# A change to a kernel

A Trainium2 kernel in raw Bass. Each change is traced through the code before it is run; then its result is given, and at the end why.

## The inputs

From the reference program:

~~~python
kernel_name = 'mk_recurrent_d1_jaxref_r8_937da6'
~~~

The reference program's inputs, by name, type and shape:

~~~text
L0_attn_x: float32 [8, 1024, 128]
L0_attn_x_proj_w: float32 [64, 128]
L0_attn_dt_proj_w: float32 [128, 32]
L0_attn_dt_proj_b: float32 [128]
L0_attn_A_log: float32 [128, 16]
L0_attn_D: float32 [128]
L0_attn_x_proj_b_w: float32 [64, 128]
L0_attn_dt_proj_b_w: float32 [128, 32]
L0_attn_dt_proj_b_b: float32 [128]
L0_attn_A_b_log: float32 [128, 16]
L0_attn_D_b: float32 [128]
L0_ffn_k0: bool [256, 512]
L0_ffn_k1: bool [512, 512]
L0_ffn_k2: bool [512, 128]
L0_ffn_s0: float32 []
L0_ffn_s1: float32 []
L0_ffn_s2: float32 []
~~~

## The kernel

This version passes the check below. Parts that the changes do not touch are left out, as marked.

~~~python
from contextlib import ExitStack
import concourse.bass as bass
from concourse import mybir
F32 = mybir.dt.float32
F32R = mybir.dt.float32r
U8 = mybir.dt.uint8
ALU = mybir.AluOpType
ACT = mybir.ActivationFunctionType
AX = mybir.AxisListType
P = 128
BANK = 512
EPS = 1e-5
EXP_AND_LN = "natural_log_exp_and_others"
LOG_SLACK = 7e-8
def after(eng, sem, count):
    if isinstance(count, int) and count <= 0:
        return
    eng.wait_ge(sem, count)
def build_scan_and_gate(nc, x, x_proj, dt_proj, dt_bias, A_log, D_skip, k0, k1, k2, scales, out):
    NB, L, D = x.shape
    S = A_log[0].shape[1]
    R = dt_proj[0].shape[1]
    F = k0.shape[1]
    CH = P // S
    GROUPS = D // CH
    UNITS = 2 * GROUPS
    HALVES = L // BANK
    TILES = L // P
    TH = TILES // HALVES
    FM = F // P
# ... lines 31 to 46 stand in the diff
        (0, (13,), "net0", 1, 1), (0, (14,), "net0", 0, 1), (0, (15,), "net0", 2, 1), (0, (16,), "net0", 3, 1),
        (1, (17,), "turn", 0, 0), (1, (17,), "turn", 0, 1), (1, (18,), "delta", 0, 0), (1, (18,), "delta", 0, 1),
        (1, (20,), "B", 0, 0), (1, (20,), "B", 0, 1), (0, (21, 21, 21, 21), "net1", 0, 1),
# ... lines 50 to 52 left out
        (1, (31,), "net0", 2, 0), (1, (U + 1,), "net0", 3, 0), (1, (U + 2,), "delta", 1, 0),
        (1, (U + 2,), "delta", 1, 1), (1, (U + 3, U + 3, U + 3, U + 4), "net1", 0, 0), (1, (U + 4,), "B", 1, 0),
# ... lines 55 to 64 stand in the diff
    end = [step for step in body if step[0] == 0]
    SETUP = 3
    FIRST_CONSTANTS = 27
    with ExitStack() as ctx:
        def sb(name, shape, dt=F32):
            return ctx.enter_context(nc.sbuf_tensor(name, shape, dt))
# ... lines 71 to 82 stand in the diff
        dtT = sb("dtT", [R, 2, D])
        w_delta = sb("w_delta", [D, 2, D])
        w_B = sb("w_B", [D, 2, P])
        w_C = sb("w_C", [D, 2, P])
        neg_A = sb("neg_A", [P, 2, GROUPS])
        a_nat = sb("a_nat", [GROUPS, 2, P])
        a_sc = sb("a_sc", [GROUPS, 2, P])
        a_in = sb("a_in", [P, 2, GROUPS])
        bias_dt = sb("bias_dt", [D, 2])
        skips = sb("skips", [D, 3])
        s_in = sb("s_in", [P, 3])
        s_net = sb("s_net", [P, 3])
        eps = sb("eps", [P, 1])
        x_in = sb("x_in", [P, TILES, D])
        x_res = sb("x_res", [P, TILES, D])
        xnT = sb("xnT", [D, L])
        stats = sb("stats", [P, TILES, 6])
        moments = sb("moments", [P, TILES, 2])
        rough = sb("rough", [P, TILES])
# ... lines 102 to 110 stand in the diff
        delta = sb("delta", [D, L])
# ... lines 112 to 120 stand in the diff
        ch = sb("ch", [P, NCG, L])
        k_in = ch[:, NCG - 1, :].bitcast(U8)
        k1_in = k_in[:, 0:FM * F].rearrange("p (t n) -> p t n", n=F)
        k0_in = k_in[:, FM * F:(FM + 2) * F].rearrange("p (t n) -> p t n", n=F)
        k2_in = k_in[:, (FM + 2) * F:(FM + 2) * F + FM * D].rearrange("p (t n) -> p t n", n=D)
        decay = ctx.enter_context(nc.psum_tensor("decay", [P, HALVES, BANK], F32))
        u_rep = ctx.enter_context(nc.psum_tensor("u_rep", [P, L], F32))
        y = ctx.enter_context(nc.psum_tensor("y", [P, L], F32))
        work = [ctx.enter_context(nc.psum_tensor(f"work{n}", [P, BANK], F32)) for n in range(2)]
        proj_loaded = sem("proj_loaded")
        small_loaded = sem("small_loaded")
        nets_loaded = sem("nets_loaded")
        x_loaded = sem("x_loaded")
# ... lines 134 to 146 stand in the diff
        setup_taken = [sem(f"setup_taken{n}") for n in range(2)]
        moments_ready = sem("moments_ready")
        stats_ready = sem("stats_ready")
        log_var_ready = sem("log_var_ready")
        rough_ready = sem("rough_ready")
        newton_step = sem("newton_step")
# ... lines 153 to 157 left out
        slope_ready = sem("slope_ready")
        small_ready = sem("small_ready")
# ... lines 160 to 180 stand in the diff
        gated_ready = sem("gated_ready")
        out_ready = sem("out_ready")
        def cols(half):
            return slice(half * BANK, (half + 1) * BANK)
        def steps(s, k):
            half = k if s < GROUPS else HALVES - 1 - k
            return half, slice(half * BANK, (half + 1) * BANK)
        def taken(i, ahead, units, step, arg, half):
            b = i + ahead
            if step in ("net0", "net1"):
                return (h1_ready if step == "net0" else h2_ready), FM * (HALVES * b + half) + arg + 1
# ... lines 192 to 194 left out
        class Section:
# ... lines 196 to 202 left out
            def results(self, unit, i):
                for p, (ahead, units, step, arg, half) in enumerate(self.steps):
                    if units[-1] == unit:
                        n = self.first + p
                        yield i + ahead, step, arg, half, n % 2, n // 2 + i * (self.per_batch // 2)
        assert len(body) % 2 == 0
        opening = Section(start, SETUP)
        looped = Section(body, SETUP + len(start), len(body))
        closing = Section(end, SETUP + len(start) + (NB - 1) * len(body))
        block = ctx.enter_context(nc.Block())
        @block.sync
        def _(sp):
            def load_x(b):
                after(sp, xnT_ready, HALVES * b)
                sp.dma_start(x_in[:], x[b].rearrange("(j p) d -> p j d", p=P)).then_inc(x_loaded, 16)
# ... lines 218 to 229 stand in the diff
            def spread_delta(b, s):
                n = UNITS * b + s
                d, g = s // GROUPS, group(s % GROUPS)
                if s % GROUPS == 0:
                    after(sp, delta_stored, 16 * (2 * b + d + 1))
                else:
                    after(sp, a_ready[HALVES - 1], n - ND + (2 if s % GROUPS == GROUPS - 1 else 1))
                sp.dma_start(d_rep[:, s % ND, :],
                             delta_rows[d, g * CH:(g + 1) * CH, :].unsqueeze(0).to_broadcast([S, CH, L]))\
# ... lines 239 to 245 left out
            for d in range(2):
                sp.dma_start(xp_sb[:, d, :], x_proj[d]).then_inc(proj_loaded, 16)
                sp.dma_start(dt_sb[:, d, :], dt_proj[d]).then_inc(proj_loaded, 16)
                sp.dma_start(a_nat[:, d, :], A_log[d].rearrange("(g c) s -> g (c s)", c=CH)).then_inc(proj_loaded, 16)
            for d in range(2):
                sp.dma_start(bias_dt[:, d:d + 1], dt_bias[d].rearrange("(p a) -> p a", a=1)).then_inc(small_loaded, 16)
                sp.dma_start(skips[:, d:d + 1], D_skip[d].rearrange("(p a) -> p a", a=1)).then_inc(small_loaded, 16)
            for n in range(3):
                sp.dma_start(s_in[:, n:n + 1], scales[n].partition_broadcast(P)).then_inc(small_loaded, 16)
            sp.dma_start(k0_in, k0.rearrange("(t p) n -> p t n", p=P)).then_inc(nets_loaded, 16)
            sp.dma_start(k1_in, k1.rearrange("(t p) n -> p t n", p=P)).then_inc(nets_loaded, 16)
            sp.dma_start(k2_in, k2.rearrange("(t p) n -> p t n", p=P)).then_inc(nets_loaded, 16)
            def units(i, now=True, following=True, more=True):
                for s in range(LEAD, UNITS + LEAD):
# ... lines 260 to 277 stand in the diff
            with sp.Fori(0, NB - 2) as i:
                units(i)
            units(NB - 2, more=False)
            units(NB - 1, following=False)
            sp.wait_ge(moved, 16 * (1 + HALVES) * NB)
        @block.gpsimd
        def _(pool):
            pool.memset(ident[:], 0.0).then_inc(ident_zero, 1)
# ... lines 286 to 312 stand in the diff
                after(pool, summed, UNITS // QUADS * b + (s - NCG) // QUADS + 1)
                if s % GROUPS == 0:
                    after(pool, C_ready, HALVES * (2 * b + s // GROUPS + 1))
                pool.tensor_tensor(ch[:, s % NCG, :], h[:, s % NH, :], C_rep[s // GROUPS][:], ALU.mult)\
                    .then_inc(ch_ready, 1)
            def units(i, first, last, now=True, following=True):
# ... lines 319 to 330 stand in the diff
                        small_log1p(2 * (i + 1) + 1)
                    if s == AT["softplus_1"] and following:
                        softplus(i + 1, 1)
            units(-1, LEAD, UNITS + LEAD, now=False)
            with pool.Fori(0, NB - 1) as i:
                units(i, LEAD, UNITS + LEAD)
            units(NB - 1, LEAD, UNITS + 1, following=False)
        @block.scalar
        def _(act):
            act.preload_act_table_set(EXP_AND_LN)
            def finish_constants():
# ... lines 342 to 344 left out
                act.mul(neg_A[:], neg_A[:], -1.0).then_inc(act_step, 1)
                act.mul(s_net[:, 0:1], s_in[:, 0:1], 4.0).then_inc(act_step, 1)
# ... lines 347 to 355 stand in the diff
                after(act, d_rep_loaded[s % ND], 16 * (UNITS // ND * b + s // ND + 1))
                after(act, scanned[k], n)
                act.activation(decay[:, k, :], d_rep[:, s % ND, steps(s, k)[1]], ACT.Exp,
                               scale=neg_A[:, s // GROUPS, g:g + 1])\
                    .then_inc(a_ready[k], 1)
            def evacuate(b, step, arg, half, bank, use):
                after(act, work_full[bank], use + 1)
                src = work[bank]
                if step == "turn":
                    after(act, u_ready, 2 * b)
# ... lines 366 to 373 stand in the diff
                        .then_inc(z_taken, 1)
                elif step == "B":
                    act.copy(B_rep[arg][:, cols(half)], src[:]).then_inc(B_ready, 1)
# ... lines 377 to 386 stand in the diff
                after(act, net_out, HALVES * (b + 1))
                act.activation(gate[:], gate[:], ACT.Silu, scale=s_net[:, 2:3]).then_inc(gate_ready, 1)
                act.preload_act_table_set(EXP_AND_LN)
            def rough_rstd(b):
                after(act, moments_ready, b + 1)
                act.activation(rough[:], moments[:, :, 1], ACT.Ln, bias=eps[:, 0:1]).then_inc(log_var_ready, 1)
                after(act, log_var_ready, b + 1)
                act.activation(rough[:], rough[:], ACT.Exp, scale=-0.5).then_inc(rough_ready, 1)
            def normalise(b):
                after(act, newton_step, 4 * (b + 1))
                for j in range(TILES):
                    last = act.activation(x_in[:, j, :], x_in[:, j, :], ACT.Identity, scale=rstd[:, j:j + 1],
                                          bias=shift[:, j:j + 1])
                last.then_inc(xn_ready, 1)
            def exp_of(phase):
                after(act, z_taken, HALVES * (phase + 1))
                act.activation(ez[:], ez[:], ACT.Exp, scale=-1.0).then_inc(e_ready, 1)
                after(act, e_ready, phase + 1)
                after(act, log1p_ready, phase)
                act.activation(small[:], ez[:], ACT.Identity, scale=-0.5, bias=1.0).then_inc(slope_ready, 1)
            def log_of(b, d):
# ... lines 408 to 417 stand in the diff
                        decay_half(*((i, s - 1) if s <= UNITS else (i + 1, s - 1 - UNITS)), 1)
                    if (now and s < UNITS) or (following and s >= UNITS):
                        decay_half(*((i, s) if s < UNITS else (i + 1, s - UNITS)), 0)
                    for b, step, arg, half, bank, use in sec.results(s, i):
                        if step != "store":
                            evacuate(b, step, arg, half, bank, use)
                    if s == AT["silu"] and now:
                        silu(i)
                    if s == AT["rough_rstd"] and following:
                        rough_rstd(i + 1)
                        if not now:
                            act.wait_ge(small_loaded, 16 * 7)
                    if s == AT["normalise"] and following and now:
                        normalise(i + 1)
                    if s == AT["exp_0"] and following:
                        exp_of(2 * (i + 1))
                    if s == AT["log_0"] and following:
# ... lines 435 to 448 stand in the diff
            units(NB - 1, closing, LEAD, UNITS + LEAD, following=False)
        @block.vector
        def _(dve):
            dve.memset(eps[:], EPS).then_inc(dve_step, 1)
            dve.wait_ge(proj_loaded, 16 * 6)
            for d in range(2):
                last = dve.tensor_copy(a_sc[:, d, :].rearrange("g (s c) -> g s c", c=CH),
                                       a_nat[:, d, :].rearrange("g (c s) -> g s c", s=S))
            last.then_inc(a_ordered, 1)
            def statistics(b):
                after(dve, x_loaded, 16 * (b + 1))
                for j in range(TILES):
                    last = dve.bn_stats(stats[:, j, :], x_in[:, j, :])
                last.then_inc(stats_ready, 1)
            def aggregate():
# ... lines 464 to 482 stand in the diff
                    for w, at in ((w_B, R), (w_C, R + S)):
                        src = work[0][:, d * (R + 2 * S) + at:d * (R + 2 * S) + at + S]
                        last = dve.tensor_copy(w[:, d, :].rearrange("p (s c) -> p s c", c=CH),
                                               src.unsqueeze(2).to_broadcast([D, S, CH]))
                last.then_inc(setup_taken[0], 1)
                dve.wait_ge(work_full[1], 1)
                dve.tensor_copy(a_in[:].rearrange("p d g -> p (d g)"), work[1][:, 2 * D:2 * D + 2 * GROUPS])
                dve.tensor_copy(dtT[:].rearrange("r d m -> r (d m)"), work[1][0:R, 0:2 * D])\
                    .then_inc(setup_taken[1], 1)
            def normalise_first():
                dve.wait_ge(newton_step, 4)
                for j in range(TILES):
                    last = dve.tensor_scalar(x_in[:, j, :], x_in[:, j, :], rstd[:, j:j + 1], shift[:, j:j + 1],
                                             ALU.mult, ALU.add)
                last.then_inc(xn_ready, 1)
            def finish_weights():
                dve.wait_ge(work_full[0], 2)
                dve.tensor_copy(w_delta[:].rearrange("r d m -> r (d m)"), work[0][:, 0:2 * D])\
                    .then_inc(setup_taken[0], 1)
                dve.wait_ge(nets_loaded, 16 * 3)
                dve.tensor_tensor(w0[:], k0_in[:, 0, :], k0_in[:, 1, :], ALU.subtract).then_inc(dve_step, 1)
                dve.tensor_scalar(w1[:], k1_in, 2.0, -1.0, ALU.mult, ALU.add).then_inc(dve_step, 1)
                dve.tensor_scalar(w2[:], k2_in, 2.0, -1.0, ALU.mult, ALU.add).then_inc(dve_step, 1)
                dve.wait_ge(small_loaded, 16 * 7)
                dve.tensor_tensor(skips[:, 2:3], skips[:, 0:1], skips[:, 1:2], ALU.add).then_inc(dve_step, 1)
                dve.wait_ge(ident_ready, 1)
                dve.wait_ge(dve_step, 5)
                dve.tensor_scalar(skip_diag[:], ident[:], skips[:, 2:3], None, ALU.mult).then_inc(dve_step, 1)
                dve.tensor_reduce(gather_at[:], ident[:].rearrange("p (s c) -> p c s", c=CH), AX.X, ALU.add)\
                    .then_inc(gather_summed, 1)
                dve.wait_ge(gather_zero, 1)
                dve.wait_ge(gather_summed, 1)
                for r in range(PER_Q):
                    last = dve.tensor_copy(gather[:, r, r * CH:(r + 1) * CH], gather_at[:])
                last.then_inc(gather_ready, 1)
            def first_softplus():
                dve.wait_ge(slope_ready, 1)
                dve.tensor_tensor(small[:], small[:], ez[:], ALU.mult).then_inc(small_ready, 1)
                log1p(0, 0)
                dve.wait_ge(log1p_ready, 1)
                dve.tensor_tensor(delta[:], delta[:], pos[:], ALU.add).then_inc(delta_ready, 1)
            def log1p(b, d):
                after(dve, ln_ready, 2 * b + d + 1)
                after(dve, small_ready, 2 * b + d + 1)
                dve.scalar_tensor_tensor(out=delta[:], in0=delta[:], scalar=-LOG_SLACK, in1=small[:],
                                         op0=ALU.add, op1=ALU.max).then_inc(log1p_ready, 1)
# ... lines 529 to 541 stand in the diff
                dve.tensor_tensor(h[:, s % NH, :], u_rep[:], B_rep[s // GROUPS][:], ALU.mult).then_inc(bx_ready, 1)
            def scan(b, s, k):
                n = UNITS * b + s
                half, t = steps(s, k)
                into = h[:, s % NH, t]
                a = decay[:, k, :]
                if s >= GROUPS:
                    into, a = h[:, s % NH, (half + 1) * BANK - 1:(half * BANK or None) and half * BANK - 1:-1], \
# ... lines 550 to 567 stand in the diff
                dve.tensor_tensor(gate[:], y[:], gate[:], ALU.mult).then_inc(gated_ready, 1)
            def add_residual(b, half, bank, use):
                after(dve, work_full[bank], use + 1)
                after(dve, moved, 16 * (1 + HALVES) * b + 16)
                dve.tensor_tensor(x_res[:, half * TH:(half + 1) * TH, :],
                                  work[bank][:].rearrange("p (j d) -> p j d", d=D),
                                  x_res[:, half * TH:(half + 1) * TH, :], ALU.add).then_inc(out_ready, 1)
            def units(i, sec, first, last, now=True, following=True):
                for s in range(first, last):
# ... lines 577 to 583 stand in the diff
                    if (now and s < UNITS) or (following and s >= UNITS):
                        scan(*((i, s) if s < UNITS else (i + 1, s - UNITS)), 0)
                    if s == AT["statistics"] and following:
                        statistics(i + 1)
                    if s == AT["aggregate"] and following:
# ... lines 589 to 599 stand in the diff
                        else:
# ... lines 601 to 618 stand in the diff
                        if step == "store":
                            add_residual(b, half, bank, use)
            units(-1, opening, LEAD, UNITS + LEAD, now=False)
            with dve.Fori(0, NB - 1) as i:
                units(i, looped, LEAD, UNITS + LEAD)
            units(NB - 1, closing, LEAD, UNITS + LEAD, following=False)
        @block.tensor
        def _(pe):
            pe.wait_ge(proj_loaded, 16 * 6)
            pe.wait_ge(ident_ready, 1)
            pe.wait_ge(a_ordered, 1)
            W = R + 2 * S
            for d in range(2):
                last = pe.transpose(work[0][:, d * W:(d + 1) * W], xp_sb[:, d, :], ident[0:W, 0:W])
            last.then_inc(work_full[0], 1)
            for d in range(2):
                last = pe.transpose(work[1][0:R, d * D:(d + 1) * D], dt_sb[:, d, :], ident[:])
            for d in range(2):
                last = pe.transpose(work[1][:, 2 * D + d * GROUPS:2 * D + (d + 1) * GROUPS],
                                    a_sc[:, d, :], ident[0:GROUPS, 0:GROUPS])
            last.then_inc(work_full[1], 1)
            pe.wait_ge(setup_taken[0], 1)
            pe.wait_ge(setup_taken[1], 1)
            for d in range(2):
# ... lines 643 to 659 stand in the diff
                n = UNITS * b + s
                after(pe, ch_ready, n + 1)
                for half in range(HALVES):
                    for q in range(QUADS):
                        last = pe.matmul(y[q * Q:(q + 1) * Q, cols(half)], gather[:, (s % GROUPS) // QUADS, :],
                                         ch[:, (s - QUADS + 1 + q) % NCG, cols(half)], start=False,
                                         stop=(s == UNITS - 1), skip_group_check=True)
                last.then_inc(summed, 1)
# ... lines 668 to 679 left out
            def background(b, step, arg, half, bank, t):
                dst = work[bank]
                if step == "turn":
                    if half == 0:
                        after(pe, xn_ready, b + 1)
                    for j in range(TH):
                        last = pe.transpose(dst[:, j * P:(j + 1) * P], x_in[:, half * TH + j, :], ident[:])
                elif step in ("delta", "B", "C"):
                    if step == "delta" and arg == 0 and half == 0:
                        after(pe, xnT_ready, HALVES * (b + 1))
                    w = {"delta": w_delta, "B": w_B, "C": w_C}[step]
                    last = pe.matmul(dst[:], w[:, arg, :], xnT[:, cols(half)], start=True, stop=True)
                elif step == "net0":
# ... lines 693 to 710 stand in the diff
                    after(pe, gated_ready, b + 1)
                    for j in range(TH):
                        at = (half * TH + j) * P
                        last = pe.transpose(dst[:, j * P:(j + 1) * P], gate[:, at:at + P], ident[:])
# ... lines 715 to 721 stand in the diff
                    if s == AT["skip_term"] and following:
# ... lines 723 to 729 stand in the diff
                            bank_free(sec, i, p)
                        background(b, step, arg, half, bank, t)
            units(-1, opening, LEAD, UNITS + LEAD, now=False)
            with pe.Fori(0, NB - 1) as i:
                units(i, looped, LEAD, UNITS + LEAD)
            units(NB - 1, closing, LEAD, UNITS + LEAD, following=False)
# ... lines 736 to 761 left out
~~~

## The check

Each version is built for the chip and then run in the instruction-level simulator with its race detector on. The run must end, and the outputs must be finite and agree with the reference within bounds. A version can fail by a data race, a semaphore race, a deadlock, NaN or inf, wrong values, a read of memory that it has not written, or a refusal by the build. The simulator fills memory that was never written with NaN and refuses most reads of bytes that still belong to an earlier tile.

## Change 1, to the kernel above

~~~diff
--- before.py
+++ after.py
@@ -31,16 +31,25 @@
     QUADS = 4
     Q = P // QUADS
     PER_Q = GROUPS // QUADS
-    NH = 4
+    NH = 8
     NCG = 8
     ND = 4
     AHEAD = 2
-    GPSIMD_TILES = (3, 2)
+    NU = 2
+    U_AHEAD = 5
+    SHARE = 4
+    BX_AHEAD = 3
     LEAD = 9
     assert D == P and F == BANK and HALVES == 2 and GROUPS == 16
-    assert NB > 2 and UNITS % NCG == 0 and UNITS % NH == 0
+    assert NB > 2 and UNITS % NCG == 0 and UNITS % NH == 0 and QUADS == SHARE
     def group(k):
         return PER_Q * (k % QUADS) + k // QUADS
+    def on_gpsimd(s):
+        return s % SHARE == SHARE - 1
+    def by_vector(b, s):
+        return (UNITS - UNITS // SHARE) * b + s - s // SHARE
+    def by_gpsimd(b, s):
+        return UNITS // SHARE * b + s // SHARE
     U = UNITS
     body = [
         (0, (9, 9, 9, 10), "net1", 2, 0), (0, (10, 10, 10, 10), "net1", 3, 0), (0, (11, 11, 12, 12), "net2", 0, 0),
@@ -55,10 +64,10 @@
         (1, (U + 5,), "B", 1, 1), (1, (U + 5, U + 5, U + 5, U + 5), "net1", 1, 0), (0, (U + 6,), "store", 0, 0),
         (0, (U + 6,), "store", 0, 1), (1, (U + 8,), "C", 1, 0), (1, (U + 8,), "C", 1, 1)]
     AT = dict(
-        u_1=9, statistics=9, high_u_1=10, low_u_1=11, aggregate=11, rough_rstd=12,
-        inverse=13, normalise=14, low_h1_half1_gpsimd=15, low_h1_half1_vector=18, exp_0=19, small_0=20, log_0=22,
-        log1p_0=23, softplus_0=23, u_0=26, high_u_0=28, low_u_0=28, silu=30,
-        low_h1_half0_gpsimd=U, low_h1_half0_vector=U + 2, exp_1=U + 3, small_1=U + 3, log_1=U + 5, log1p_1=U + 6,
+        u_1=9, statistics=9, aggregate=11, rough_rstd=12,
+        inverse=13, normalise=14, exp_0=19, small_0=20, log_0=22,
+        log1p_0=23, softplus_0=23, u_0=26, silu=30,
+        exp_1=U + 3, small_1=U + 3, log_1=U + 5, log1p_1=U + 6,
         softplus_1=U + 6, skip_term=U + 6, gate_y=U + 3)
     start = [(1, tuple(min(u, UNITS - 2) for u in units) if step == "net0" else units, step, arg, half)
              for ahead, units, step, arg, half in body if ahead == 1]
@@ -71,12 +80,12 @@
         def sem(name):
             return ctx.enter_context(nc.semaphore(name))
         ident = sb("ident", [P, P])
-        spread = sb("spread", [P, GROUPS // 2, P], F32R)
+        spread = sb("spread", [P, PER_Q, P])
         gather = sb("gather", [P, PER_Q, Q])
         gather_at = sb("gather_at", [P, CH])
         skip_diag = sb("skip_diag", [P, P])
         w0 = sb("w0", [P, F])
-        w1 = sb("w1", [P, FM, F], F32R)
+        w1 = sb("w1", [P, FM, F])
         w2 = sb("w2", [P, FM, D])
         xp_sb = sb("xp_sb", [R + 2 * S, 2, D])
         dt_sb = sb("dt_sb", [D, 2, R])
@@ -102,9 +111,8 @@
         newton = sb("newton", [P, TILES])
         rstd = sb("rstd", [P, TILES])
         shift = sb("shift", [P, TILES])
-        h1_lo = sb("h1_lo", [P, FM, BANK], F32R)
-        h1_hi = sb("h1_hi", [P, FM, BANK], F32R)
-        hidden = sb("hidden", [P, FM, BANK])
+        h1 = sb("h1", [P, FM, BANK])
+        h2 = sb("h2", [P, FM, BANK])
         gate = sb("gate", [D, L])
         ez = sb("ez", [D, L])
         small = sb("small", [D, L])
@@ -112,9 +120,9 @@
         delta_rows = nc.dram_tensor("delta_rows", [2, D, L], F32).ap()
         d_rep = sb("d_rep", [P, ND, L])
         pos = sb("pos", [D, L])
-        u_hi = sb("u_hi", [D, L], F32R)
-        u_lo = sb("u_lo", [D, L], F32R)
-        stack = [sb(f"u_stack{d}", [P, 2, L], F32R) for d in range(2)]
+        u = sb("u", [D, 2, L])
+        u_rows = nc.dram_tensor("u_rows", [2, P // QUADS, L], F32).ap()
+        u_sb = sb("u_sb", [P, NU, L])
         B_rep = [sb(f"B_rep{d}", [P, L]) for d in range(2)]
         C_rep = [sb(f"C_rep{d}", [P, L]) for d in range(2)]
         h = sb("h", [P, NH, L])
@@ -134,13 +142,11 @@
         moved = sem("moved")
         ident_zero = sem("ident_zero")
         ident_ready = sem("ident_ready")
-        spread_zero = sem("spread_zero")
         spread_built = sem("spread_built")
         a_ordered = sem("a_ordered")
         gather_zero = sem("gather_zero")
         gather_summed = sem("gather_summed")
         gather_ready = sem("gather_ready")
-        const_ready = sem("const_ready")
         dve_step = sem("dve_step")
         act_step = sem("act_step")
         work_full = [sem(f"work_full{n}") for n in range(2)]
@@ -160,21 +166,20 @@
         log1p_ready = sem("log1p_ready")
         delta_ready = sem("delta_ready")
         u_ready = sem("u_ready")
-        u_hi_ready = sem("u_hi_ready")
-        u_lo_ready = sem("u_lo_ready")
-        u_stacked = sem("u_stacked")
+        u_stored = sem("u_stored")
+        u_sb_loaded = [sem(f"u_sb_loaded{n}") for n in range(NU)]
         delta_stored = sem("delta_stored")
         d_rep_loaded = [sem(f"d_rep_loaded{n}") for n in range(ND)]
         B_ready = sem("B_ready")
         C_ready = sem("C_ready")
         h1_ready = sem("h1_ready")
-        h1_lo_ready = [sem("h1_lo_ready_pool"), sem("h1_lo_ready_dve")]
         h2_ready = sem("h2_ready")
         net_out = sem("net_out")
         gate_ready = sem("gate_ready")
         a_ready = [sem(f"a_ready{n}") for n in range(HALVES)]
         u_rep_ready = sem("u_rep_ready")
         bx_ready = sem("bx_ready")
+        bx_gpsimd_ready = sem("bx_gpsimd_ready")
         scanned = [sem(f"scanned{n}") for n in range(HALVES)]
         ch_ready = sem("ch_ready")
         summed = sem("summed")
@@ -218,12 +223,20 @@
             def load_residual(b):
                 after(sp, moved, 16 * (1 + HALVES) * b)
                 sp.dma_start(x_res[:], x[b].rearrange("(j p) d -> p j d", p=P)).then_inc(moved, 16)
-            def stack_u(b, d):
-                for place, part, ready in ((0, u_hi, u_hi_ready), (P // 2, u_lo, u_lo_ready)):
-                    after(sp, ready, 2 * b + d + 1)
-                    for t in range(2):
-                        sp.dma_start(stack[d][place:place + P // 2, t, :].bitcast(F32),
-                                     part[t * P // 2:(t + 1) * P // 2, :].bitcast(F32)).then_inc(u_stacked, 16)
+            def store_u(b, d):
+                after(sp, u_ready, 2 * b + d + 1)
+                sp.dma_start(u_rows[d], u[P - P // QUADS:P, d, :]).then_inc(u_stored, 16)
+            def spread_u(b, s):
+                n = by_gpsimd(b, s)
+                d, r = s // GROUPS, s % GROUPS // QUADS
+                if r == 0:
+                    after(sp, u_stored, 16 * (2 * b + d + 1))
+                else:
+                    after(sp, bx_gpsimd_ready, n - NU + (2 if r == PER_Q - 1 else 1))
+                slot = s // SHARE % NU
+                sp.dma_start(u_sb[:, slot, :],
+                             u_rows[d, r * CH:(r + 1) * CH, :].unsqueeze(0).to_broadcast([S, CH, L]))\
+                    .then_inc(u_sb_loaded[slot], 16)
             def store_delta(b, d):
                 after(sp, delta_ready, 2 * b + d + 1)
                 sp.dma_start(delta_rows[d], delta[:]).then_inc(delta_stored, 16)
@@ -260,18 +273,21 @@
                     m = s + AHEAD
                     if (now and m < UNITS) or (following and m >= UNITS):
                         spread_delta(*((i, m) if m < UNITS else (i + 1, m - UNITS)))
+                    m = s + U_AHEAD
+                    if on_gpsimd(m) and ((now and m < UNITS) or (following and m >= UNITS)):
+                        spread_u(*((i, m) if m < UNITS else (i + 1, m - UNITS)))
                     if s == AT["u_1"] and now:
                         store_delta(i, 1)
-                    if s == AT["low_u_1"] + 1 and now:
-                        stack_u(i, 1)
-                    if s == AT["low_u_1"] + 2 and now:
+                    if s == AT["u_1"] + 2 and now:
+                        store_u(i, 1)
+                    if s == AT["u_1"] + 3 and now:
                         load_residual(i)
                     if s == AT["normalise"] + 6 and following and more:
                         load_x(i + 2)
                     if s == AT["u_0"] and following:
                         store_delta(i + 1, 0)
-                    if s == AT["low_u_0"] + 1 and following:
-                        stack_u(i + 1, 0)
+                    if s == AT["u_0"] + 1 and following:
+                        store_u(i + 1, 0)
                     if s == UNITS + 7 and now:
                         store(i)
             units(-1, now=False)
@@ -286,27 +302,41 @@
             pool.wait_ge(ident_zero, 1)
             pool.affine_select(out=ident[:], in_=ident[:], compare_op=ALU.not_equal, fill=1.0, base=0,
                                pattern=[[-1, P]], channel_multiplier=1).then_inc(ident_ready, 1)
-            flat = ch[:, 0, :]
-            pool.memset(flat, 0.0).then_inc(spread_zero, 1)
-            for n in range(2):
-                pool.wait_ge(spread_zero, n + 1)
-                pool.affine_select(out=flat.rearrange("p (g s c) -> p g s c", g=GROUPS // 2, s=S),
-                                   in_=flat.rearrange("p (g s c) -> p g s c", g=GROUPS // 2, s=S),
-                                   compare_op=ALU.not_equal, fill=1.0, base=-n * P // 2,
-                                   pattern=[[-CH, GROUPS // 2], [0, S], [-1, CH]],
-                                   channel_multiplier=1).then_inc(spread_built if n else spread_zero, 1)
+            pool.wait_ge(ident_ready, 1)
+            for q in range(QUADS):
+                rows = slice(q * Q, (q + 1) * Q)
+                for r in range(PER_Q):
+                    at = q * Q + r * CH
+                    last = pool.tensor_copy(spread[rows, r, :].rearrange("k (s c) -> k s c", c=CH),
+                                            ident[rows, at:at + CH].unsqueeze(1).to_broadcast([Q, S, CH]))
+            last.then_inc(spread_built, 1)
             pool.memset(gather[:], 0.0).then_inc(gather_zero, 1)
+            def inverse(b):
+                after(pool, rough_ready, b + 1)
+                pool.scalar_tensor_tensor(out=newton[:], in0=moments[:, :, 1], scalar=EPS, in1=rough[:],
+                                         op0=ALU.add, op1=ALU.mult).then_inc(newton_step, 1)
+                after(pool, newton_step, 4 * b + 1)
+                pool.scalar_tensor_tensor(out=newton[:], in0=newton[:], scalar=-0.5, in1=rough[:],
+                                         op0=ALU.mult, op1=ALU.mult).then_inc(newton_step, 1)
+                after(pool, newton_step, 4 * b + 2)
+                pool.scalar_tensor_tensor(out=rstd[:], in0=newton[:], scalar=1.5, in1=rough[:],
+                                         op0=ALU.add, op1=ALU.mult).then_inc(newton_step, 1)
+                after(pool, newton_step, 4 * b + 3)
+                pool.scalar_tensor_tensor(out=shift[:], in0=moments[:, :, 0], scalar=-1.0, in1=rstd[:],
+                                         op0=ALU.mult, op1=ALU.mult).then_inc(newton_step, 1)
             def small_log1p(phase):
                 after(pool, slope_ready, phase + 1)
                 pool.tensor_tensor(small[:], small[:], ez[:], ALU.mult).then_inc(small_ready, 1)
-            def low_h1(b, half):
-                tiles = slice(0, GPSIMD_TILES[half])
-                after(pool, h1_ready, FM * (HALVES * b + half) + GPSIMD_TILES[half])
-                pool.tensor_tensor(h1_lo[:, tiles, :], hidden[:, tiles, :], h1_hi[:, tiles, :].bitcast(F32),
-                                   ALU.subtract).then_inc(h1_lo_ready[0], 1)
             def softplus(b, d):
                 after(pool, log1p_ready, 2 * b + d + 1)
                 pool.tensor_tensor(delta[:], delta[:], pos[:], ALU.add).then_inc(delta_ready, 1)
+            def input_term(b, s):
+                after(pool, u_sb_loaded[s // SHARE % NU], 16 * (UNITS // SHARE // NU * b + s // SHARE // NU + 1))
+                if s % GROUPS == SHARE - 1:
+                    after(pool, B_ready, HALVES * (2 * b + s // GROUPS + 1))
+                after(pool, ch_ready, UNITS * b + s - NH + 1)
+                pool.tensor_tensor(h[:, s % NH, :], u_sb[:, s // SHARE % NU, :], B_rep[s // GROUPS][:], ALU.mult)\
+                    .then_inc(bx_gpsimd_ready, 1)
             def times_C(b, s):
                 n = UNITS * b + s
                 after(pool, scanned[HALVES - 1], n + 1)
@@ -319,12 +349,13 @@
                 for s in range(first, last):
                     if (now and s <= UNITS) or (following and s > UNITS):
                         times_C(*((i, s - 1) if s <= UNITS else (i + 1, s - 1 - UNITS)))
+                    m = s + BX_AHEAD
+                    if on_gpsimd(m) and ((now and m < UNITS) or (following and m >= UNITS)):
+                        input_term(*((i, m) if m < UNITS else (i + 1, m - UNITS)))
+                    if s == AT["inverse"] and following:
+                        inverse(i + 1)
                     if s == AT["small_0"] and following and now:
                         small_log1p(2 * (i + 1))
-                    if s == AT["low_h1_half1_gpsimd"] and now:
-                        low_h1(i, 1)
-                    if s == AT["low_h1_half0_gpsimd"] and following:
-                        low_h1(i + 1, 0)
                     if s == AT["softplus_0"] and following and now:
                         softplus(i + 1, 0)
                     if s == AT["small_1"] and following:
@@ -347,9 +378,6 @@
                 act.mul(s_net[:, 1:2], s_in[:, 1:2], 2.0).then_inc(act_step, 1)
                 act.mul(s_net[:, 2:3], s_in[:, 2:3], 1.0).then_inc(act_step, 1)
                 act.wait_ge(act_step, 5)
-                act.wait_ge(spread_built, 1)
-                act.copy(spread[:].rearrange("p g m -> p (g m)"), ch[:, 0, :]).then_inc(const_ready, 1)
-                act.wait_ge(const_ready, 1)
             def decay_half(b, s, k):
                 n = UNITS * b + s
                 g = group(s % GROUPS)
@@ -366,8 +394,7 @@
                     act.copy(xnT[:, cols(half)], src[:]).then_inc(xnT_ready, 1)
                 elif step == "delta":
                     phase = 2 * b + arg
-                    after(act, u_hi_ready, phase)
-                    after(act, u_lo_ready, phase)
+                    after(act, delta_ready, phase)
                     after(act, small_ready, phase)
                     act.activation(ez[:, cols(half)], src[:], ACT.Abs, bias=bias_dt[:, arg:arg + 1])
                     act.activation(pos[:, cols(half)], src[:], ACT.Relu, bias=bias_dt[:, arg:arg + 1])\
@@ -377,10 +404,9 @@
                 elif step == "C":
                     act.copy(C_rep[arg][:, cols(half)], src[:]).then_inc(C_ready, 1)
                 elif step == "net0":
-                    act.activation(hidden[:, arg, :], src[:], ACT.Relu, scale=s_net[:, 0:1])
-                    act.activation(h1_hi[:, arg, :], src[:], ACT.Relu, scale=s_net[:, 0:1]).then_inc(h1_ready, 1)
+                    act.activation(h1[:, arg, :], src[:], ACT.Relu, scale=s_net[:, 0:1]).then_inc(h1_ready, 1)
                 elif step == "net1":
-                    act.activation(hidden[:, arg, :], src[:], ACT.Relu, scale=s_net[:, 1:2]).then_inc(h2_ready, 1)
+                    act.activation(h2[:, arg, :], src[:], ACT.Relu, scale=s_net[:, 1:2]).then_inc(h2_ready, 1)
                 elif step == "net2":
                     act.copy(gate[:, cols(half)], src[:]).then_inc(net_out, 1)
             def silu(b):
@@ -408,10 +434,6 @@
                 after(act, u_ready, 2 * b + d)
                 after(act, delta_stored, 16 * (2 * b + d))
                 act.activation(delta[:], ez[:], ACT.Ln, bias=1.0).then_inc(ln_ready, 1)
-            def high_u(phase):
-                after(act, u_ready, phase + 1)
-                after(act, u_stacked, 64 * phase)
-                act.copy(u_hi[:], pos[:]).then_inc(u_hi_ready, 1)
             def units(i, sec, first, last, now=True, following=True):
                 for s in range(first, last):
                     if (now and s <= UNITS) or (following and s > UNITS):
@@ -435,14 +457,10 @@
                         log_of(i + 1, 0)
                         if not now:
                             finish_constants()
-                    if s == AT["high_u_0"] and following:
-                        high_u(2 * (i + 1))
                     if s == AT["exp_1"] and following:
                         exp_of(2 * (i + 1) + 1)
                     if s == AT["log_1"] and following:
                         log_of(i + 1, 1)
-                    if s == AT["high_u_1"] and now:
-                        high_u(2 * i + 1)
             units(-1, opening, LEAD, UNITS + LEAD, now=False)
             with act.Fori(0, NB - 1) as i:
                 units(i, looped, LEAD, UNITS + LEAD)
@@ -464,19 +482,6 @@
                 for j in range(TILES):
                     last = dve.bn_aggr(moments[:, j, :], stats[:, j, :])
                 last.then_inc(moments_ready, 1)
-            def inverse(b):
-                after(dve, rough_ready, b + 1)
-                dve.scalar_tensor_tensor(out=newton[:], in0=moments[:, :, 1], scalar=EPS, in1=rough[:],
-                                         op0=ALU.add, op1=ALU.mult).then_inc(newton_step, 1)
-                after(dve, newton_step, 4 * b + 1)
-                dve.scalar_tensor_tensor(out=newton[:], in0=newton[:], scalar=-0.5, in1=rough[:],
-                                         op0=ALU.mult, op1=ALU.mult).then_inc(newton_step, 1)
-                after(dve, newton_step, 4 * b + 2)
-                dve.scalar_tensor_tensor(out=rstd[:], in0=newton[:], scalar=1.5, in1=rough[:],
-                                         op0=ALU.add, op1=ALU.mult).then_inc(newton_step, 1)
-                after(dve, newton_step, 4 * b + 3)
-                dve.scalar_tensor_tensor(out=shift[:], in0=moments[:, :, 0], scalar=-1.0, in1=rstd[:],
-                                         op0=ALU.mult, op1=ALU.mult).then_inc(newton_step, 1)
             def prepare_projections():
                 dve.wait_ge(work_full[0], 1)
                 for d in range(2):
@@ -529,13 +534,10 @@
             def delta_times_x(b, d):
                 after(dve, delta_ready, 2 * b + d + 1)
                 after(dve, xnT_ready, HALVES * (b + 1))
-                dve.tensor_tensor(pos[:], delta[:], xnT[:], ALU.mult).then_inc(u_ready, 1)
-            def low_u(phase):
-                after(dve, u_hi_ready, phase + 1)
-                dve.tensor_tensor(u_lo[:], pos[:], u_hi[:].bitcast(F32), ALU.subtract).then_inc(u_lo_ready, 1)
+                dve.tensor_tensor(u[:, d, :], delta[:], xnT[:], ALU.mult).then_inc(u_ready, 1)
             def input_term(b, s):
                 n = UNITS * b + s
-                after(dve, u_rep_ready, n + 1)
+                after(dve, u_rep_ready, by_vector(b, s) + 1)
                 if s % GROUPS == 0:
                     after(dve, B_ready, HALVES * (2 * b + s // GROUPS + 1))
                 after(dve, ch_ready, n - NH + 1)
@@ -550,18 +552,16 @@
                         decay[:, k, ::-1]
                 after(dve, a_ready[k], n + 1)
                 if k == 0:
-                    after(dve, bx_ready, n + 1)
+                    if on_gpsimd(s):
+                        after(dve, bx_gpsimd_ready, by_gpsimd(b, s) + 1)
+                    else:
+                        after(dve, bx_ready, by_vector(b, s) + 1)
                     initial = 0.0
                 else:
                     after(dve, scanned[0], n + 1)
                     edge = BANK - 1 if s < GROUPS else BANK
                     initial = h[:, s % NH, edge:edge + 1]
                 dve.tensor_tensor_scan(into, a, into, initial, ALU.mult, ALU.add).then_inc(scanned[k], 1)
-            def low_h1(b, half):
-                tiles = slice(GPSIMD_TILES[half], FM)
-                after(dve, h1_ready, FM * (HALVES * b + half + 1))
-                dve.tensor_tensor(h1_lo[:, tiles, :], hidden[:, tiles, :], h1_hi[:, tiles, :].bitcast(F32),
-                                  ALU.subtract).then_inc(h1_lo_ready[1], 1)
             def gate_y(b):
                 after(dve, summed, UNITS // QUADS * (b + 1))
                 after(dve, gate_ready, b + 1)
@@ -577,7 +577,7 @@
                     if s == AT["aggregate"] and following:
                         after(dve, stats_ready, i + 2)
                         after(dve, xn_ready, i + 1)
-                    if (now and s < UNITS) or (following and s >= UNITS):
+                    if not on_gpsimd(s) and ((now and s < UNITS) or (following and s >= UNITS)):
                         input_term(*((i, s) if s < UNITS else (i + 1, s - UNITS)))
                     if (now and s <= UNITS) or (following and s > UNITS):
                         scan(*((i, s - 1) if s <= UNITS else (i + 1, s - 1 - UNITS)), 1)
@@ -589,11 +589,9 @@
                         aggregate()
                         if not now:
                             prepare_projections()
-                    if s == AT["inverse"] and following:
-                        inverse(i + 1)
-                        if not now:
-                            normalise_first()
-                            finish_weights()
+                    if s == AT["inverse"] and not now:
+                        normalise_first()
+                        finish_weights()
                     if s == AT["log1p_0"] and following:
                         if now:
                             log1p(i + 1, 0)
@@ -601,18 +599,10 @@
                             first_softplus()
                     if s == AT["u_0"] and following:
                         delta_times_x(i + 1, 0)
-                    if s == AT["low_u_0"] and following:
-                        low_u(2 * (i + 1))
-                    if s == AT["low_h1_half1_vector"] and now:
-                        low_h1(i, 1)
-                    if s == AT["low_h1_half0_vector"] and following:
-                        low_h1(i + 1, 0)
                     if s == AT["log1p_1"] and following:
                         log1p(i + 1, 1)
                     if s == AT["u_1"] and now:
                         delta_times_x(i, 1)
-                    if s == AT["low_u_1"] and now:
-                        low_u(2 * i + 1)
                     if s == AT["gate_y"] and now:
                         gate_y(i)
                     for b, step, arg, half, bank, use in sec.results(s, i):
@@ -643,17 +633,14 @@
                 last = pe.matmul(work[0][:, d * D:(d + 1) * D], xp_sb[0:R, d, :], dtT[:, d, :],
                                  start=True, stop=True)
             last.then_inc(work_full[0], 1)
-            def selected(s):
+            def replicate_u(b, s):
                 d, g = s // GROUPS, group(s % GROUPS)
-                return d, g // (GROUPS // 2), spread[:, g % (GROUPS // 2), :]
-            def replicate_u(b, s):
-                n = UNITS * b + s
-                d, t, sel = selected(s)
+                rows = slice(g // PER_Q * Q, (g // PER_Q + 1) * Q)
                 if s % GROUPS == 0:
-                    after(pe, u_stacked, 64 * (2 * b + d + 1))
-                after(pe, bx_ready, n)
+                    after(pe, u_ready, 2 * b + d + 1)
+                after(pe, bx_ready, by_vector(b, s))
                 for half in range(HALVES):
-                    last = pe.matmul(u_rep[:, cols(half)], sel, stack[d][:, t, cols(half)],
+                    last = pe.matmul(u_rep[:, cols(half)], spread[rows, g % PER_Q, :], u[rows, d, cols(half)],
                                      start=True, stop=True)
                 last.then_inc(u_rep_ready, 1)
             def sum_states(b, s):
@@ -693,18 +680,16 @@
                     last = pe.matmul(dst[:], w0[:, arg * P:(arg + 1) * P], xnT[:, cols(half)],
                                      start=True, stop=True)
                 elif step == "net1":
-                    if t == 0 and arg == 0:
-                        for n in range(2):
-                            after(pe, h1_lo_ready[n], HALVES * b + half + 1)
-                    for part in (h1_hi, h1_lo):
-                        last = pe.matmul(dst[:], w1[:, t, arg * P:(arg + 1) * P], part[:, t, :],
-                                         start=(t == 0 and part is h1_hi), stop=(t == FM - 1 and part is h1_lo))
+                    if arg == 0:
+                        after(pe, h1_ready, FM * (HALVES * b + half) + t + 1)
+                    last = pe.matmul(dst[:], w1[:, t, arg * P:(arg + 1) * P], h1[:, t, :],
+                                     start=(t == 0), stop=(t == FM - 1))
                     if t < FM - 1:
                         return
                 elif step == "net2":
                     if t == 0:
                         after(pe, h2_ready, FM * (HALVES * b + half + 1))
-                    last = pe.matmul(dst[:], w2[:, t, :], hidden[:, t, :], start=(t == 0), stop=(t == FM - 1))
+                    last = pe.matmul(dst[:], w2[:, t, :], h2[:, t, :], start=(t == 0), stop=(t == FM - 1))
                     if t < FM - 1:
                         return
                 elif step == "store":
@@ -715,7 +700,7 @@
                 last.then_inc(work_full[bank], 1)
             def units(i, sec, first, last, now=True, following=True):
                 for s in range(first, last):
-                    if (now and s < UNITS) or (following and s >= UNITS):
+                    if not on_gpsimd(s) and ((now and s < UNITS) or (following and s >= UNITS)):
                         replicate_u(*((i, s) if s < UNITS else (i + 1, s - UNITS)))
                     if s % QUADS == 3 and (now and s - 4 < UNITS or following and s - 4 >= UNITS):
                         sum_states(*((i, s - 4) if s - 4 < UNITS else (i + 1, s - 4 - UNITS)))
@@ -723,7 +708,7 @@
                         skip_term(i + 1)
                     if s == FIRST_CONSTANTS and not now:
                         pe.wait_ge(dve_step, 6)
-                        pe.wait_ge(const_ready, 1)
+                        pe.wait_ge(spread_built, 1)
                         pe.wait_ge(gather_ready, 1)
                     for b, step, arg, half, bank, p, t in sec.parts(s, i):
                         if t == 0:
~~~

### Trace

1. Hunks, in order.
- Constants: `NH` 4→8, `NU=2`, `U_AHEAD=5`, `SHARE=4`, `BX_AHEAD=3`, `on_gpsimd`, `by_vector`, `by_gpsimd`.
- `AT`: the low/high split entries go.
- Buffers: `spread` and `w1` become F32; `h1`/`h2` replace three tiles; `u`, `u_sb` and DRAM `u_rows` replace `u_hi`, `u_lo` and `stack`.
- Semaphores: `u_stored`, `u_sb_loaded[2]` and `bx_gpsimd_ready` in; `spread_zero`, `const_ready`, `u_stacked` and the hi/lo ones out.
- SP: `store_u`, `spread_u`.
- Pool: `spread` built directly, `inverse` moved here, `input_term` added.
- ACT: constant copy and hi/lo work removed; "delta" waits `delta_ready`.
- DVE: `delta_times_x` writes `u`; `scan` picks its semaphore; every fourth `input_term` is skipped.
- PE: K=32 `replicate_u`, single-pass `net1`, `net2` from `h2`.

2. Space per partition, with F=512, FM=4. Added: `h` 16 KiB, `u` 8, `u_sb` 8. Removed: one of three 8 KiB hidden tiles, `u_hi`/`u_lo` 8, `stack` 16, half of `spread` 2. Net is -2 KiB. PSUM stays 2+2+2+2 banks.

3. Do the channels match? `group(k)` is 4*(k%4)+k//4. For s=3, 7, 11, 15 it gives 12..15, channels 96+8r. `u[P - P // QUADS:P, d, :]` stores 96..127, and `u_rows[d, r * CH:(r + 1) * CH]` takes 8r. The broadcast `[S, CH, L]` gives the (s c) order used by `delta_rows`. For PE, g=4q+r selects rows 32q..32q+31, and `spread[rows, r, s*8+c] = ident[rows, 32q+8r+c]` picks channel 32q+8r+c. Correct values.

4. PE operands: `spread[rows, ...]` and `u[rows, ...]` share start partitions 0, 32 or 64; q=3 goes to Pool. Could different row tiles collide in a `u_rep` bank? The Trainium skill's PSUM page warns about two such writes in flight. `after(pe, bx_ready, by_vector(b, s))` is between them: unit 4 waits 3, the DVE reads of 0, 1, 2. Unit 16 waits 12. Each read had waited for its matmul, so there is no overlap.

5. Counts. `by_vector(0,5)=4`, and units 0, 1, 2, 4 precede it; DVE waits `u_rep_ready` 5. Batch 1 starts at 24. `by_gpsimd(0,3)=0`, `(0,31)=7`, `(1,3)=8`. `scan(3,0)` waits `bx_gpsimd_ready` 1. All agree.

6. Coverage. SP at s=9..40 handles m=14..45: 15..31 of i, then 35, 39, 43 of i+1. Pool has m=12..43, the same set. The prologue does 3, 7, 11 of batch 0. The final Pool range ends at s=32, after unit 31's input at s=28. No unit is missed or repeated.

7. `u_sb` reuse. Index n uses the slot of n-2 and must see `bx_gpsimd_ready` ≥ n-1. For r=1, 2 the wait is n-1. For r=3 it is n. For r=0 only `u_stored` is waited, but the preceding r=3 waited for its own n, which equals this unit's n-1. Closed. Load counts are 4 per slot per batch: s=11 waits 16*(4b+2), which is right. The earlier load on the slot was consumed first, so no two DMAs mix on one semaphore.

8. `u_rows` reuse. `store_u(i+1,0)` at s=27 follows `spread_u(i,31)` at s=26, which waited 8i+7, past s=15's index 8i+3. `store_u(i,1)` at s=11 follows `spread_u(i,15)` at s=10, which waited 8i+3, past the old s=31's 8i-1. DRAM reads are over before each overwrite.

9. `u` reuse. DVE writes `u[:,1,:]` at s=9. PE's last old read is unit 30, whose `u_rep_ready` DVE waited for. The old store was waited through `u_stored`→`u_sb_loaded`→`bx_gpsimd_ready` by scan 19. The d=0 write at s=26 closes likewise with unit 14 and scan 3.

10. `h` with eight slots. Both input terms wait `ch_ready` n-7, so the Pool product of n-8 is over. Does the looser bound expose `C_rep[1]`, overwritten at s=40? PE's `sum_states` at s=39 waits `ch_ready` 36, before the C matmul that ACT waits for; the last old reader is index 31. `B_rep[0]` at s=20: `sum_states(i,15)` at s=19 waits `ch_ready` 16, after scan 15 and so after its input. `B_rep[1]` at 36: `sum_states(i,31)` at 35 does the same. First Pool read of each B is at s=3 or 19, and `s % GROUPS == SHARE - 1` waits `B_ready`.

11. `inverse` on Pool. `moments` is ordered through `moments_ready`→`rough_ready`. Its steps wait on `newton_step` between themselves. DVE overwrites `moments` after `xn_ready`, which needs all four steps. `rstd` and `shift` are safe by the same chain. Operands are SBUF only. The Trainium skill does not say whether GpSimd takes `scalar_tensor_tensor`; that remains a build risk.

12. `pos`/`ez`/`small`. "delta" evacuation waits `delta_ready` phase, so the softplus that read `pos` is over; `small_ready` covers the Pool read of `ez`. `pos` no longer holds u, so dropping the hi/lo waits leaves no reader. `delta` keeps `u_ready` and `delta_stored`.

13. `net1`: does `h1_ready` base+t+1 cover tile t? Half 1 evacuates arg 1 at 13, then arg 0 at 14, so base+1 alone would not prove tile 0. The two "turn" entries at 17 reuse the banks of args 2 and 3, and `taken` returns `FM * ... + arg + 1`, up to base+4. PE passes these before 21. For half 0 the two "delta" entries at 34 follow args 2 and 3, before 35. `bank_free` itself is not printed, but its count comes from `taken`. `h1` is rewritten only behind later PE work, whose `work_full` ACT awaits; `h2` likewise for the printed net2 before the net1 at 21.

14. Setup. `spread` copies wait `ident_ready`; each Pool core writes its own partitions, `last` carries `spread_built`, and PE waits it at 27, before unit 0 at 32. ACT no longer needs `ch` slot 0. `gather_zero` is still incremented.

15. Deadlock? SP at s waits Pool's input from about step s-2. Pool at s needs the load issued at SP s-2. At s=14 SP needs `u_stored` from 11, from DVE 9, from Pool softplus at the previous 38. At 30 it needs SP 27, DVE 26, Pool 23. Prologue `inverse(0)` at 13 needs ACT 12 and DVE 11, and DVE waits for it at 13. Every edge goes back to earlier work.

16. Weighing: no fault found. The riskiest access is the Pool write of `h` from `u_sb`, closed by `after(pool, ch_ready, UNITS * b + s - NH + 1)` and by the r=3 wait in `spread_u`. What remains is builder acceptance of the Pool `scalar_tensor_tensor` and the unprinted `bank_free`. The forecast is a pass.

Verdict before the run: it passes the check (chance of passing: 83 in 100).

### Result

The version was refused by the build.

~~~text
ValueError: I-495: Engine Pool is invalid for TensorScalarPtr instruction. Must be DVE. A scalar_tensor_tensor runs only on the Vector engine (DVE), and the compiler refuses the program. Use nc.vector.scalar_tensor_tensor
  line 299, in build_scan_and_gate: @block.gpsimd
  line 365, in _: units(-1, LEAD, UNITS + LEAD, now=False)
  line 356, in units: inverse(i + 1)
  line 316, in inverse: pool.scalar_tensor_tensor(out=newton[:], in0=moments[:, :, 1], scalar=EPS, in1=rough[:],
~~~

## Trying a fix

Step 11 named this build risk. I-495 refuses Pool's first `scalar_tensor_tensor`, line 316, in `inverse`, reached from line 356; the other three in that function would follow. The message requires DVE, so definition and call return to Vector; no other printed Pool line uses that instruction.

~~~diff
--- before.py
+++ after.py
@@ -312,17 +312,4 @@
             last.then_inc(spread_built, 1)
             pool.memset(gather[:], 0.0).then_inc(gather_zero, 1)
-            def inverse(b):
-                after(pool, rough_ready, b + 1)
-                pool.scalar_tensor_tensor(out=newton[:], in0=moments[:, :, 1], scalar=EPS, in1=rough[:],
-                                         op0=ALU.add, op1=ALU.mult).then_inc(newton_step, 1)
-                after(pool, newton_step, 4 * b + 1)
-                pool.scalar_tensor_tensor(out=newton[:], in0=newton[:], scalar=-0.5, in1=rough[:],
-                                         op0=ALU.mult, op1=ALU.mult).then_inc(newton_step, 1)
-                after(pool, newton_step, 4 * b + 2)
-                pool.scalar_tensor_tensor(out=rstd[:], in0=newton[:], scalar=1.5, in1=rough[:],
-                                         op0=ALU.add, op1=ALU.mult).then_inc(newton_step, 1)
-                after(pool, newton_step, 4 * b + 3)
-                pool.scalar_tensor_tensor(out=shift[:], in0=moments[:, :, 0], scalar=-1.0, in1=rstd[:],
-                                         op0=ALU.mult, op1=ALU.mult).then_inc(newton_step, 1)
             def small_log1p(phase):
                 after(pool, slope_ready, phase + 1)
@@ -353,6 +340,4 @@
                     if on_gpsimd(m) and ((now and m < UNITS) or (following and m >= UNITS)):
                         input_term(*((i, m) if m < UNITS else (i + 1, m - UNITS)))
-                    if s == AT["inverse"] and following:
-                        inverse(i + 1)
                     if s == AT["small_0"] and following and now:
                         small_log1p(2 * (i + 1))
@@ -483,4 +468,17 @@
                     last = dve.bn_aggr(moments[:, j, :], stats[:, j, :])
                 last.then_inc(moments_ready, 1)
+            def inverse(b):
+                after(dve, rough_ready, b + 1)
+                dve.scalar_tensor_tensor(out=newton[:], in0=moments[:, :, 1], scalar=EPS, in1=rough[:],
+                                         op0=ALU.add, op1=ALU.mult).then_inc(newton_step, 1)
+                after(dve, newton_step, 4 * b + 1)
+                dve.scalar_tensor_tensor(out=newton[:], in0=newton[:], scalar=-0.5, in1=rough[:],
+                                         op0=ALU.mult, op1=ALU.mult).then_inc(newton_step, 1)
+                after(dve, newton_step, 4 * b + 2)
+                dve.scalar_tensor_tensor(out=rstd[:], in0=newton[:], scalar=1.5, in1=rough[:],
+                                         op0=ALU.add, op1=ALU.mult).then_inc(newton_step, 1)
+                after(dve, newton_step, 4 * b + 3)
+                dve.scalar_tensor_tensor(out=shift[:], in0=moments[:, :, 0], scalar=-1.0, in1=rstd[:],
+                                         op0=ALU.mult, op1=ALU.mult).then_inc(newton_step, 1)
             def prepare_projections():
                 dve.wait_ge(work_full[0], 1)
@@ -590,7 +588,9 @@
                         if not now:
                             prepare_projections()
-                    if s == AT["inverse"] and not now:
-                        normalise_first()
-                        finish_weights()
+                    if s == AT["inverse"] and following:
+                        inverse(i + 1)
+                        if not now:
+                            normalise_first()
+                            finish_weights()
                     if s == AT["log1p_0"] and following:
                         if now:
~~~

The four instructions stand on DVE as in the version that passed, with the same waits and four increments of `newton_step` per batch, so no count or buffer changes. Pool keeps `input_term`, the spread copies and softplus work. The remaining risk is a second fault that the refusal hid: the new `u_sb` and `h` slot counts, the 32-row matmuls or the `h1_ready` waits. Those recount correctly from the printed lines, so a pass is likely. Chance of passing: 82 in 100.

The patched version failed with a data race.

~~~text
RaceCondition: Serialization hazard (Pool instruction with Q7 core 0 writing SBUF partitions 32-47 then Pool instruction with Q7 core 2 writing SBUF partitions 32-47): the earlier instruction is Pool instruction #15 and engine Pool is only synchronized with Pool instructions through #7 when the current instruction issues; two Q7 cores both reading, or both writing, the same 16 SBUF partitions at the same time can corrupt data and hang the Pool engine (seen on trn2 hardware). Make the Pool engine wait for the earlier instruction's completion before it issues the current one.
Earlier instruction:
I-484 :  PL TensorCopy out=[dt.float32@spread_set+16768:[[512, 32], [1, 128]]] in=[dt.float32@ident_set+4152:[[128, 32], [0, 16], [1, 8]]] 
Current instruction:
I-493 :  PL Memset out=[dt.float32@gather_set:[[128, 128], [1, 128]]] mode=Const constant=0  update:S[gather_zero]++1
~~~

### A second try, on top of the first

The build refusal is gone, and a race that it hid shows. In the new `spread` loop every copy covers 32 partitions. Pool counts Q7 cores from an operand's start partition, so I-484, Pool instruction #15, uses core 0 on partitions 32-47 (q=1, r=3: column 32+24=56, as in `ident_set+4152`). The `gather` memset, I-493, spans 128 partitions, so core 2 writes 32-47. Between them no wait stands: Pool is synchronized only through #7, from `ident_ready`. Change 1 brought this in; the old constants used all 128 partitions. Pool must wait for the copies before the memset. `last` already raises `spread_built`, so one wait suffices, and every later printed Pool operation starts at partition 0. The copies themselves share a core assignment wherever they overlap, and follow `ident_ready`.

~~~diff
--- before.py
+++ after.py
@@ -311,4 +311,5 @@
                                             ident[rows, at:at + CH].unsqueeze(1).to_broadcast([Q, S, CH]))
             last.then_inc(spread_built, 1)
+            pool.wait_ge(spread_built, 1)
             pool.memset(gather[:], 0.0).then_inc(gather_zero, 1)
             def small_log1p(phase):
~~~

The wait makes Pool see the last of the sixteen copies, and the earlier ones before it in Pool order, so neither the memset nor later full-height work can meet a shifted core assignment. It needs only Pool's own earlier work, so it cannot deadlock, and PE's wait for the same count of 1 is unchanged. What weighs against a pass is a later fault in the unit loops, which the detector may not have reached. Chance of passing: 84 in 100.

The patched version passed the check.

The run confirms both repairs together: with `inverse` on DVE the build accepts the program, and the wait on `spread_built` closes the race. It was not run on a chip. Both patches cure their faults. Given up is the move of `inverse` to Pool; `input_term` and the `spread` copies stay there. No other printed place needs mending.

## Why change 1 failed

Two rules decide the case. By the build's message, a `scalar_tensor_tensor` runs only on the Vector engine; in the passing kernel the same arithmetic was issued as `dve.scalar_tensor_tensor`, so the engine protected it.

The second rule is that a Pool instruction's Q7 cores are counted from the start partition of its operand. Two Pool instructions whose operands start at different partitions can therefore put two cores on the same 16 partitions, even in unrelated tensors. Program order does not hold one back for the other.

Before the change the printed Pool operations all started at partition 0, and each core kept its own 16 partitions throughout. The copies that start at `q * Q` ended that protection.

On a chip. The build refuses this version, so no program exists and nothing reaches a chip.

The trace in hindsight. Step 11 reached the first place and then left it open, calling whether GpSimd takes `scalar_tensor_tensor` "a build risk" after clearing only order and memory. Step 16 still opened its weighing with "no fault found", which treated an unsettled engine rule as a small residue. Four instructions of one kind depended on it. Its list of what remains was also short, since it left out the missing wait between the `spread` copies and the `gather` memset.

The printed code gave a sign: every `scalar_tensor_tensor` printed from the passing kernel is on `dve`. The Pool lines printed there use `memset`, `affine_select` and `tensor_tensor`.

Step 14 is wrong in saying that "each Pool core writes its own partitions". The copies cover 32 partitions from `q * Q`, so the first two cores write all of them. The step looked at the wait before the copies, on `ident_ready`, and at the reader on PE, but not at the order of the Pool instruction after the copies, the `gather` memset. That the two write different tensors did not help: the run of the first patch ended in a race there, and the patched version waits on `spread_built` before the memset.

To carry over. When work moves to Pool, check each instruction kind for legality on Pool before its waits: `scalar_tensor_tensor` is refused there. Then compare the start partitions of Pool instructions that no completion wait separates, whether or not they stand next to each other: here eight copies lie between the two. Put a completion wait between two in which different Q7 cores both read, or both write, the same 16 partitions, whatever tensors they touch.
